# A change to a kernel

A Trainium2 kernel in Tile for eight cores. Each change is traced through the code before it is run; then its result is given, and at the end why.

## The inputs

From the reference program:

~~~python
kernel_name = 'mk_flamingo_gated_d1_seqx_r8_34ac9a'
~~~

The reference program's inputs, by name, type and shape, before any split over the cores:

~~~text
x: bfloat16 [16, 128, 256]
ctx_2048: bfloat16 [16, 128, 256]
g_xattn: bfloat16 [1]
g_ffn: bfloat16 [1]
L0_xattn_ssm_kernel: bfloat16 [16, 256]
L0_xattn_D: bfloat16 [16]
L0_ffn_w_norm: bfloat16 [256]
L0_ffn_w_router: bfloat16 [256, 32]
L0_ffn_w_gate: bfloat16 [32, 256, 176]
L0_ffn_w_up: bfloat16 [32, 256, 176]
L0_ffn_w_down: bfloat16 [32, 176, 256]
L0_ffn_sw_gate: bfloat16 [256, 704]
L0_ffn_sw_up: bfloat16 [256, 704]
L0_ffn_sw_down: bfloat16 [704, 256]
L0_ffn_w_shared_gate: bfloat16 [256, 1]
~~~

## The kernel

This version passes the check below.

~~~python
from concourse import mybir, bass
from concourse.masks import make_identity
BF = mybir.dt.bfloat16
F32 = mybir.dt.float32
F16 = mybir.dt.float16
U16 = mybir.dt.uint16
U8 = mybir.dt.uint8
I32 = mybir.dt.int32
ALU = mybir.AluOpType
ACT = mybir.ActivationFunctionType
ALL = ("core_a", "core_b", "hbm")
FT = [(0, 128), (128, 128), (256, 128), (384, 128), (512, 128), (640, 64)]
def bc(a, dim, n):
    shp = list(a.shape)
    shp[dim] = n
    return a.broadcast_to(shp)
def input_shard_spec():
    return {
        "x": (None, ALL, None),
        "ctx_2048": (None, ALL, None),
        "L0_xattn_ssm_kernel": (ALL, None),
        "L0_xattn_D": (ALL,),
        "L0_ffn_w_gate": (ALL, None, None),
        "L0_ffn_w_up": (ALL, None, None),
        "L0_ffn_w_down": (ALL, None, None),
    }
def kernel(tc, ins, outs):
    nc = tc.nc
    out = outs[0]
    G = [list(range(8))]
    pid = nc.partition_id()
    def kernel(sb, cp, psum_mm, psum_tr, psum_acc, every, mall, yall, fin):
        v, s, g, te, sy = nc.vector, nc.scalar, nc.gpsimd, nc.tensor, nc.sync
        def T(shape, dt=BF, name=None, pool=sb):
            return pool.tile(shape, dt, name=name)
        def mm(name="mm"):
            return psum_mm.tile([128, 512], F32, name=name, tag="mm")
        def tr(shape, dt, name="tr"):
            return psum_tr.tile(shape, dt, name=name, tag="tr")
        def acc(name="acc"):
            return psum_acc.tile([128, 512], F32, name=name, tag="acc")
        rows = lambda a, t: a[:, :, :].rearrange("b r l -> (b r) l")[t * 128:(t + 1) * 128, :]
        rows2 = lambda a: a[:, :, :].rearrange("b r l -> (b r) l").rearrange("(t p) l -> p t l", t=2)
        kp = nc.dram_tensor("kp", [2, 384], BF)
        ka = kp.ap()
        ctx_sb = T([128, 2, 256], name="ctx_sb")
        x_sb = T([128, 2, 256], name="x_sb")
        wz = T([128, 512], name="wz")
        Dsb = T([128, 2], name="Dsb")
        gg = T([128, 2], name="gg")
        Tk = T([128, 2, 256], name="Tk")
        wr = T([128, 2, 33], name="wr")
        wn = T([128, 2], name="wn")
        swg = T([128, 2, 704], name="swg")
        swu = T([128, 2, 704], name="swu")
        swd = T([128, 6, 256], name="swd")
        wg = T([128, 4, 2, 176], name="wg")
        wu = T([128, 4, 2, 176], name="wu")
        wd = T([88, 4, 2, 256], name="wd")
        dum = T([128, 2], F32, name="dum")
        sy.dma_start(out=ctx_sb[:], in_=rows2(ins["ctx_2048"]))
        s.dma_start(out=ka[:, 128:384], in_=ins["L0_xattn_ssm_kernel"][:, :])
        zer = T([2, 128], name="zer")
        v.memset(zer[:], 0.0)
        sy.dma_start(out=x_sb[:], in_=rows2(ins["x"]))
        sy.dma_start(out=ka[:, 0:128], in_=zer[:])
        sy.dma_start(out=Dsb[:], in_=bc(ins["L0_xattn_D"][:].unsqueeze(0), 0, 128))
        sy.dma_start(out=gg[:, 0:1], in_=bc(ins["g_xattn"][:].unsqueeze(0), 0, 128))
        sy.dma_start(out=gg[:, 1:2], in_=bc(ins["g_ffn"][:].unsqueeze(0), 0, 128))
        sy.dma_start(out=Tk[:], in_=bass.AP(tensor=ka.tensor, offset=ka.offset + 1, ap=[[1, 128], [384, 2], [1, 256]]))
        sy.dma_start(out=wr[:, :, 0:32], in_=ins["L0_ffn_w_router"][:, :].rearrange("(k p) e -> p k e", k=2))
        sy.dma_start(out=wr[:, :, 32:33], in_=ins["L0_ffn_w_shared_gate"][:, :].rearrange("(k p) e -> p k e", k=2))
        sy.dma_start(out=wn[:], in_=ins["L0_ffn_w_norm"][:].rearrange("(k p) -> p k", k=2))
        sy.dma_start(out=swg[:], in_=ins["L0_ffn_sw_gate"][:, :].rearrange("(k p) f -> p k f", k=2))
        sy.dma_start(out=swu[:], in_=ins["L0_ffn_sw_up"][:, :].rearrange("(k p) f -> p k f", k=2))
        sd = ins["L0_ffn_sw_down"]
        sy.dma_start(out=swd[:, 0:5, :], in_=sd[0:640, :].rearrange("(k p) d -> p k d", k=5))
        sy.dma_start(out=swd[0:64, 5, :], in_=sd[640:704, :])
        sy.dma_start(out=wg[:], in_=ins["L0_ffn_w_gate"][:, :, :].rearrange("e (k p) f -> p e k f", k=2))
        sy.dma_start(out=wu[:], in_=ins["L0_ffn_w_up"][:, :, :].rearrange("e (k p) f -> p e k f", k=2))
        sy.dma_start(out=wd[:], in_=ins["L0_ffn_w_down"][:, :, :].rearrange("e (k p) d -> p e k d", k=2))
        v.memset(dum[:], 0.0)
        v.memset(wz[:], 0.0)
        s.activation(dum[:], dum[:], ACT.Tanh)
        ident = T([128, 128], name="ident")
        make_identity(nc, ident[:])
        id32 = T([128, 128], F32, name="id32")
        id16 = T([128, 128], F16, name="id16")
        mhalf = T([128, 2], F32, name="mhalf")
        ones = T([128, 128], name="ones")
        TR = T([128, 128], name="TR")
        Z = T([128, 240], name="Z")
        anti = T([128, 128], name="anti")
        av32 = T([128, 128], F32, name="av32")
        sel = lambda o, i, pat, base, cm: g.affine_select(out=o, in_=i, pattern=pat, compare_op=ALU.is_ge, fill=0.0, base=base, channel_multiplier=cm)
        v.memset(ones[:], 1.0)
        v.memset(av32[:], 1.0 / 256)
        v.memset(anti[:], 0.0)
        v.memset(mhalf[:], -0.5)
        v.tensor_copy(id32[:], ident[:])
        v.tensor_copy(id16[:], ident[:])
        g.affine_select(out=anti[:], in_=anti[:], compare_op=ALU.not_equal, fill=1.0, base=-127, pattern=[[1, 128]], channel_multiplier=1)
        iota16 = T([128, 128, 14], name="iota16")
        g.iota(iota16[:], pattern=[[1, 128], [0, 14]], base=1, channel_multiplier=0, allow_small_or_imprecise_dtypes=True)
        iop = T([128, 1], F32, name="iop")
        g.iota(iop[:], pattern=[[0, 1]], base=1, channel_multiplier=1, allow_small_or_imprecise_dtypes=True)
        rst = T([128, 4, 16], name="rst")
        v.memset(rst[:], 1.0)
        v.memset(rst[:, :, 0:1], 0.0)
        v.memset(Z[:, 0:112], 0.0)
        v.memset(Z[:, 128:240], 1.0)
        def warm(n):
            w = mm("wps")
            for i in range(n):
                te.matmul(w[:], wz[:, 0:128], wz[:], start=True, stop=True)
        warm(4)
        tg = T([128, 2], F32, name="tg")
        crev = T([128, 2, 256], name="crev")
        ca = T([128, 2, 256], name="ca")
        cb = T([128, 2, 256], name="cb")
        kab = [[T([128, 2, 16, 16], name=f"k{w}_{t}") for t in range(2)] for w in range(3)]
        kT2, ka2, kb2 = kab
        for t in range(2):
            c0 = ctx_sb[:, t, 127:128]
            rv = bass.AP(tensor=c0.tensor, offset=c0.offset, ap=[list(c0.ap[0]), [128, 2], [-1, 128]])
            v.tensor_copy(crev[:, t].rearrange("p (a c) -> p a c", a=2), rv)
        v.tensor_scalar(ca[:].bitcast(U16), crev[:].bitcast(U16), 0xFFE0, None, ALU.bitwise_and)
        v.tensor_tensor(cb[:], crev[:], ca[:], ALU.subtract)
        for n, (t, w) in enumerate(((0, 0), (0, 1), (0, 2), (1, 0), (1, 2), (1, 1))):
            pool_, tag_ = ((psum_tr, "tr"), (psum_tr, "tr"), (psum_acc, "acc"), (psum_acc, "acc"), (psum_mm, "mm"), (psum_mm, "mm"))[n]
            pk = pool_.tile([128, 256], BF, name="kT", tag=tag_)
            for lb in range(2):
                te.transpose(pk[:, lb * 128:(lb + 1) * 128], (crev, ca, cb)[w][:, t, lb * 128:(lb + 1) * 128], ident[:])
            src = bc(pk[:].rearrange("p (b j) -> p b j", j=8).unsqueeze(2), 2, 2)
            s.activation(kab[w][t][:].rearrange("p l b (u j) -> p (l b) u j", u=2), src, ACT.Copy, scale=0.25)
            if n == 2:
                s.activation(tg[:], gg[:], ACT.Tanh)
        warm(9)
        st = T([128, 2, 6], F32, name="st")
        mv = T([128, 2, 2], F32, name="mv")
        rt = T([128, 2], F32, name="rt")
        AD = T([128, 2, 128], F16, name="AD")
        for t in range(2):
            v.bn_stats(st[:, t, :], x_sb[:, t, :])
        for t in range(2):
            v.bn_aggr(mv[:, t, :], st[:, t, :])
        v.tensor_scalar(rt[:], mv[:, :, 1], 1e-5, None, ALU.add)
        g.tensor_scalar(AD[:, 0, :], anti[:], Dsb[:, 0:1], None, ALU.mult)
        g.tensor_tensor(rt[:], rt[:], mhalf[:], ALU.pow)
        g.tensor_scalar(AD[:, 1, :], anti[:], Dsb[:, 1:2], None, ALU.mult)
        kv = [[[T([128, 16, 8, 8], F16, name=f"kv{t}{lb}{w}") for w in range(2)] for lb in range(2)] for t in range(2)]
        def mkkv(eng, t, lb, w):
            in0 = bc(kT2[t][:, lb, :, 0:8].unsqueeze(2), 2, 8)
            b0 = (ka2, kb2)[w][t][:, lb, :, 0:8]
            in1 = bass.AP(tensor=b0.tensor, offset=b0.offset, ap=[list(b0.ap[0]), [16, 16], [1, 8], [1, 8]])
            eng.tensor_tensor(kv[t][lb][w][:], in0, in1, ALU.mult)
        TA = T([128, 2, 128], F16, name="TA")
        q = [T([128, 256], F32, name=f"q{t}") for t in range(2)]
        qT2 = [T([128, 2, 16, 16], F32, name=f"qT2_{t}") for t in range(2)]
        pq = [None, None]
        def mkqn(t):
            s.activation(q[t][:], x_sb[:, t, :], ACT.Identity, scale=rt[:, t:t + 1], bias=qb[:, t:t + 1])
        def mkq(t):
            pq[t] = tr([128, 256], F32, "qT")
            for lb in range(2):
                te.transpose(pq[t][:, lb * 128:(lb + 1) * 128], q[t][:, lb * 128:(lb + 1) * 128], id32[:])
            src = bc(pq[t][:].rearrange("p (b j) -> p b j", j=8).unsqueeze(2), 2, 2)
            s.copy(qT2[t][:].rearrange("p l b (u j) -> p (l b) u j", u=2), src)
        qb = T([128, 2], F32, name="qb")
        wnf = T([128, 2], F32, name="wnf")
        mkkv(v, 0, 0, 0)
        mkkv(v, 0, 0, 1)
        v.tensor_scalar(rt[:], rt[:], tg[:, 0:1], 16.0, ALU.mult, ALU.mult)
        v.scalar_tensor_tensor(qb[:], mv[:, :, 0], -1.0, rt[:], ALU.mult, ALU.mult)
        v.tensor_tensor(TA[:], Tk[:, :, 0:128], AD[:], ALU.add)
        mkqn(0)
        mkkv(g, 1, 0, 1)
        mkkv(g, 1, 1, 1)
        mkkv(v, 0, 1, 0)
        mkkv(v, 0, 1, 1)
        mkkv(v, 1, 0, 0)
        v.tensor_scalar(wnf[:], wn[:], (1 + 1e-6) ** -0.5, None, ALU.mult)
        x1T = [acc(f"x1T{t}") for t in range(2)]
        prod = [[T([128, 8, 128], F32, name=f"prod{t}{lo}") for lo in range(2)] for t in range(2)]
        pad = [[T([128, 4, 128], F32, name=f"pad{t}{lo}") for lo in range(2)] for t in range(2)]
        Cs = {}
        def cmm(t, lo, h):
            Cs[t, lo, h] = C = mm("C")
            kvh = lambda lb, w: kv[t][lb][w][:].rearrange("p (b h) d j -> p b h (d j)", h=2)[:, :, h, :]
            Cv = C[:].rearrange("p (b c) -> p b c", b=8)
            terms = [(TA[:, h, :], lo, w) for w in range(2)]
            if lo == 1:
                terms = [(Tk[:, h, 128:256], 0, w) for w in range(2)] + terms
            for i, (st_, lb, w) in enumerate(terms):
                te.matmul(Cv, st_, kvh(lb, w), start=(i == 0), stop=(i == len(terms) - 1))
        def cprod(t, lo, h):
            C = Cs[t, lo, h]
            b0 = qT2[t][:, lo, h, 0:8]
            qv = bass.AP(tensor=b0.tensor, offset=b0.offset, ap=[list(b0.ap[0]), [32, 8], [1, 8], [1, 8]])
            pv = prod[t][lo][:].rearrange("p d (b h j) -> p b h d j", b=8, h=2)[:, :, h]
            v.tensor_tensor(pv, C[:].rearrange("p (b d j) -> p b d j", b=8, d=8), qv, ALU.mult)
        def conv(t, lo, h):
            cmm(t, lo, h)
            cprod(t, lo, h)
        def fold(eng, t, lo, h):
            hv = lambda a: a.rearrange("p d (b h j) -> p d b h j", b=8, h=2)[:, :, :, h]
            eng.tensor_tensor(hv(pad[t][lo][:]), hv(prod[t][lo][:, 0:4]), hv(prod[t][lo][:, 4:8]), ALU.add)
        def fold2(eng, t, lo):
            eng.tensor_tensor(pad[t][lo][:, 0:2], pad[t][lo][:, 0:2], pad[t][lo][:, 2:4], ALU.add)
        def dsum(t, lo):
            if lo == 0:
                for k in range(2):
                    te.matmul(x1T[t][:, k * 128:(k + 1) * 128], x_sb[:, t, k * 128:(k + 1) * 128], ident[:], start=(k == 0), stop=False)
            nd = 4 if (t, lo) == (0, 1) else 2
            for d in range(nd):
                te.matmul(x1T[t][:, lo * 128:(lo + 1) * 128], id32[:], pad[t][lo][:, d, :], start=False, stop=(d == nd - 1 and lo == 1))
        wr32 = T([128, 2, 33], F32, name="wr32")
        wrc = T([128, 2, 33], F32, name="wrc")
        cmm(0, 0, 0)
        mkq(0)
        mkqn(1)
        cmm(0, 0, 1)
        cprod(0, 0, 0)
        fold(g, 0, 0, 0)
        cprod(0, 0, 1)
        fold(g, 0, 0, 1)
        fold2(g, 0, 0)
        mkq(1)
        for k in range(2):
            s.activation(wr32[:, k, :], wr[:, k, :], ACT.Copy, scale=wnf[:, k:k + 1])
        mkkv(v, 1, 1, 0)
        conv(0, 1, 0)
        fold(g, 0, 1, 0)
        conv(0, 1, 1)
        fold(g, 0, 1, 1)
        conv(1, 0, 0)
        fold(g, 1, 0, 0)
        conv(1, 0, 1)
        fold(g, 1, 0, 1)
        fold2(g, 1, 0)
        conv(1, 1, 0)
        conv(1, 1, 1)
        fold(v, 1, 1, 0)
        fold(v, 1, 1, 1)
        fold2(v, 1, 1)
        dsum(0, 0)
        dsum(0, 1)
        wm = tr([128, 512], F32, "wm")
        for k in range(2):
            te.matmul(wm[:, 0:33], av32[:], wr32[:, k, :], start=(k == 0), stop=(k == 1))
        v.tensor_tensor(wrc[:], wr32[:], bc(wm[:, 0:33].unsqueeze(1), 1, 2), ALU.subtract)
        sel(TR[:], ones[:], [[1, 128]], 0, -1)
        v.tensor_copy(Z[:, 112:128], TR[:, bass.ds(pid * 16, 16)])
        x1s = [T([128, 256], F32, name=f"x1s{t}") for t in range(2)]
        xT = [T([128, 256], F32, name=f"xT{t}") for t in range(2)]
        lg = [None, None]
        st2 = T([128, 2, 6], F32, name="st2")
        mv2 = T([128, 2, 2], F32, name="mv2")
        rr = [T([128, 1], F32, name=f"rr{t}") for t in range(2)]
        xh = [T([128, 256], F16, name=f"xh{t}") for t in range(2)]
        m8 = [T([128, 8], F32, name=f"m8_{t}") for t in range(2)]
        nm = [T([128, 1], F32, name=f"nm{t}") for t in range(2)]
        mask = [T([128, 32], name=f"mask{t}") for t in range(2)]
        rp = T([128, 2, 32], F32, name="rp")
        lgs = [T([128, 1], F32, name=f"lgs{t}") for t in range(2)]
        x1 = [None, None]
        def xback(t):
            x1[t] = mm("x1")
            for k in range(2):
                te.transpose(x1[t][:, k * 128:(k + 1) * 128], xT[t][:, k * 128:(k + 1) * 128], id32[:])
        def logits(t):
            lg[t] = tr([128, 512], F32, "lg")
            for k in range(2):
                te.matmul(lg[t][:, 0:33], xT[t][:, k * 128:(k + 1) * 128], wrc[:, k, :], start=(k == 0), stop=(k == 1))
        def stats(t):
            v.bn_stats(st2[:, t, :], x1[t][:, 0:256])
            v.bn_aggr(mv2[:, t, :], st2[:, t, :])
            v.tensor_scalar(rr[t][:], mv2[:, t, 1:2], 1e-11 / (1 + 1e-6), None, ALU.add)
            g.tensor_tensor(rr[t][:], rr[t][:], mhalf[:, 0:1], ALU.pow)
            g.tensor_scalar(nm[t][:], m8[t][:, 0:1], rr[t][:, 0:1], -1.0, ALU.mult, ALU.mult)
        def bcast(dst, src, sem):
            inc = cp.remote_dma_broadcast_einops(dst[:], src[:], remote_sem=cp.sems[sem], repeat="R (b r) l -> S (R r) b l", sizes={"b": 8, "r": 16})
            cp.wait_inc(cp.sems[sem], inc, acquire=[dst[:]])
        def topk(t):
            l32 = lg[t][:, 0:32]
            v.max(m8[t][:], l32)
            v.memset(m8[t][:, 4:8], 3.0e38)
            v.match_replace(rp[:, t, :], m8[t][:], l32, 3.2e38)
            v.tensor_scalar(mask[t][:], rp[:, t, :], 3.1e38, None, ALU.is_ge)
        def norm(t):
            v.tensor_scalar(xh[t][:], x1[t][:, 0:256], mv2[:, t, 0:1], rr[t][:, 0:1], ALU.subtract, ALU.mult)
        ex = T([128, 2, 32], F32, name="ex")
        es = T([128, 2], F32, name="es")
        gs = T([128, 2], F32, name="gs")
        px = [None, None]
        xnT = [T([128, 2, 128], F16, name=f"xnT{t}") for t in range(2)]
        def expo(t):
            s.activation(ex[:, t, :], lg[t][:, 0:32], ACT.Exp, scale=rr[t][:, 0:1], bias=nm[t][:, 0:1], accum_out=es[:, t:t + 1])
            s.copy(lgs[t][:], lg[t][:, 32:33])
        def xntr(t):
            px[t] = psum_acc.tile([128, 2, 128], F16, name="xnTp", tag="acc")
            for k in range(2):
                te.transpose(px[t][:, k, :], xh[t][:, k * 128:(k + 1) * 128], id16[:])
        hs = [[T([128, 2, 128], name=f"hs{t}{fp}") for fp in range(3)] for t in range(2)]
        gu = {}
        def up(t, fp):
            gu[t, fp] = G_ = mm("gu")
            for i in range(2):
                f0, fs = FT[fp * 2 + i]
                for w, wt_ in enumerate((swg, swu)):
                    o = (w * 2 + i) * 128
                    for k in range(2):
                        te.matmul(G_[0:fs, o:o + 128], wt_[:, k, f0:f0 + fs], xnT[t][:, k, :], start=(k == 0), stop=(k == 1))
        def act(t, fp):
            G_ = gu[t, fp]
            sg = sb.tile([128, 256], BF, name="sg", tag="sg", bufs=3)
            hv = hs[t][fp][:].rearrange("p i c -> p (i c)")
            for r0, r1, c1 in ([(0, 128, 256)] if fp < 2 else [(0, 64, 256), (64, 128, 128)]):
                s.activation(sg[r0:r1, 0:c1], G_[r0:r1, 0:c1], ACT.Silu)
            for r0, r1, c1 in ([(0, 128, 256)] if fp < 2 else [(0, 64, 256), (64, 128, 128)]):
                v.tensor_tensor(hv[r0:r1, 0:c1], G_[r0:r1, 256:256 + c1], sg[r0:r1, 0:c1], ALU.mult)
        s.copy(xT[0][:], x1T[0][:, 0:256])
        dsum(1, 0)
        dsum(1, 1)
        s.copy(xT[1][:], x1T[1][:, 0:256])
        logits(0)
        xback(0)
        logits(1)
        xback(1)
        topk(0)
        bcast(mall[0], mask[0], 0)
        topk(1)
        bcast(mall[1], mask[1], 1)
        stats(0)
        stats(1)
        warm(2)
        for t in range(2):
            s.copy(x1s[t][:], x1[t][:, 0:256])
        norm(0)
        bcast(every[0], xh[0], 2)
        xntr(0)
        for k in range(2):
            s.activation(xnT[0][:, k, :], px[0][:, k, :], ACT.Copy, scale=wnf[:, k:k + 1])
        norm(1)
        bcast(every[1], xh[1], 3)
        expo(0)
        expo(1)
        warm(2)
        up(0, 0)
        xntr(1)
        for k in range(2):
            s.activation(xnT[1][:, k, :], px[1][:, k, :], ACT.Copy, scale=wnf[:, k:k + 1])
        s.activation(dum[:], dum[:], ACT.Silu)
        M2 = T([128, 4, 16], name="M2")
        I2 = T([128, 4, 16], name="I2")
        for t in range(2):
            v.tensor_copy(M2[:, :, t * 8:(t + 1) * 8], mall[t][:, :, bass.ds(pid * 4, 4)].rearrange("p b e -> p e b"))
        fl = lambda a: a[:].rearrange("p a b -> p (a b)")
        v.tensor_tensor_scan(fl(I2), fl(rst), fl(M2), 0.0, ALU.mult, ALU.add)
        pw = T([128, 2, 4, 8, 2], name="pw")
        pp = tr([128, 512], F32, "pp")
        pos = pp[:, 0:64].rearrange("p (e b) -> p e b", b=16)
        te.matmul(pos, TR[:], M2[:], start=True, stop=False)
        te.matmul(pos[:, :, 1:16], ones[:], I2[:, :, 0:15], start=False, stop=True)
        posx = T([128, 16, 4], name="posx")
        v.scalar_tensor_tensor(posx[:].rearrange("p b e -> p e b"), pos, 200.0, M2[:], ALU.min, ALU.mult)
        po = tr([128, 512], F32, "po")
        for t in range(2):
            for b in range(8):
                te.matmul(po[:, t * 32:t * 32 + 32], Z[:, 112 - 16 * b:240 - 16 * b], mall[t][:, b, :], start=(t == 0 and b == 0), stop=False)
        for b in range(8):
            te.matmul(po[:, 32:64], ones[:], mall[0][:, b, :], start=False, stop=(b == 7))
        Pt = {}
        xe_ps = [None, None]
        xeT = [[T([128, 2, 128], F16, name=f"xeT{ep}{k}") for k in range(2)] for ep in range(2)]
        def mkP(ep, b0, b1):
            Pt[ep, b0] = P = T([128, 128, b1 - b0, 2], name=f"P{ep}_{b0}")
            in0 = bc(posx[:, b0:b1, ep * 2:ep * 2 + 2].unsqueeze(1), 1, 128)
            v.tensor_tensor(P[:], in0, iota16[:].rearrange("p s (a e) -> p s a e", e=2)[:, :, 0:b1 - b0, :], ALU.is_equal)
            for b in range(b0, b1):
                Pt[ep, b] = P[:, :, b - b0, :]
        def gather(ep, b0, b1):
            if b0 == 0:
                xe_ps[ep] = mm(f"xe{ep}")
            for b in range(b0, b1):
                for k in range(2):
                    te.matmul(xe_ps[ep][:, k * 256:(k + 1) * 256].rearrange("p (s e) -> p s e", e=2), every[b // 8][:, b % 8, k * 128:(k + 1) * 128], Pt[ep, b], start=(b == 0 and k == 0), stop=(b == 12 and k == 1))
        def rest():
            with tc.If(need < 128):
                for ep in range(2):
                    mkP(ep, 13, 16)
                for ep in range(2):
                    gather(ep, 13, 16)
        def xevac(ep):
            s.activation(xeT[ep][0][:], xe_ps[ep][:, 0:256].rearrange("p (s e) -> p e s", e=2), ACT.Copy, scale=wnf[:, 0:1])
            v.tensor_scalar(xeT[ep][1][:], xe_ps[ep][:, 256:512].rearrange("p (s e) -> p e s", e=2), wnf[:, 1:2], None, ALU.mult)
        re_ = lambda a: a.rearrange("p (R e) -> p R e", e=4)
        v.reciprocal(es[:], es[:])
        for t in range(2):
            v.tensor_scalar(pw[:, 1, :, :, t].rearrange("p e R -> p R e"), ex[:, t, :].rearrange("p (R e) -> p R e", e=4), es[:, t:t + 1], tg[:, 1:2], ALU.mult, ALU.mult)
        for t in range(2):
            v.scalar_tensor_tensor(pw[:, 0, :, :, t].rearrange("p e R -> p R e"), re_(po[:, t * 32:t * 32 + 32]), 200.0, re_(mask[t][:]), ALU.min, ALU.mult)
        mkP(0, 0, 4)
        cnt = T([128, 1], I32, name="cnt")
        v.tensor_reduce(cnt[96:128, :], pos[96:128, :, 12], axis=mybir.AxisListType.X, op=ALU.min)
        up(0, 1)
        pT_ps = tr([128, 128], BF, "pT")
        te.transpose(pT_ps[:], pw[:].rearrange("p i e R t -> p (i e R t)"), ident[:])
        pT8 = T([64, 128], U8, name="pT8")
        wT = T([128, 128], name="wT")
        s.copy(pT8[:], pT_ps[0:64, :])
        s.copy(wT[64:128, :], pT_ps[64:128, :])
        pd = nc.dram_tensor("pd", [64, 128], U8)
        wdr = nc.dram_tensor("wdr", [64, 128], BF)
        pda, wda = pd.ap(), wdr.ap()
        sy.dma_start(out=pda[:, :], in_=pT8[:])
        s.dma_start(out=wda[:, :], in_=wT[64:128, :])
        pB, wB = [None] * 4, [None] * 4
        def rowload(dst, a, e):
            w = dst is wB
            dst[e] = sb.tile([128, 8, 2, 128], BF if w else U8, name="wB" if w else "pB", tag="wB" if w else "pB", bufs=3)
            sy.dma_start(out=dst[e][:].rearrange("p R t k -> p (R t k)"), in_=bass.AP(tensor=a.tensor, offset=a.offset + e * 2048, ap=[[0, 128], [1, 2048]]))
        for dst, a, e in ((pB, pda, 0), (pB, pda, 3), (wB, wda, 0), (wB, wda, 3), (pB, pda, 1), (wB, wda, 1)):
            rowload(dst, a, e)
        mkP(0, 4, 9)
        mkP(0, 9, 13)
        act(0, 0)
        mkP(1, 0, 1)
        up(0, 2)
        gather(0, 0, 12)
        gather(1, 0, 1)
        need = nc.values_load(cnt[127:128, 0:1], engines=[mybir.EngineType.PE, mybir.EngineType.DVE])
        rest()
        act(0, 1)
        mkP(1, 1, 7)
        act(0, 2)
        gather(0, 12, 13)
        xevac(0)
        mkP(1, 7, 13)
        up(1, 0)
        up(1, 1)
        r1 = T([128, 2], F32, name="r1")
        b1 = T([128, 2], F32, name="b1")
        b2 = T([128, 2], F32, name="b2")
        gl = T([128, 2], F32, name="gl")
        base = [T([128, 256], F32, name=f"base{t}") for t in range(2)]
        g.tensor_scalar(r1[:], mv2[:, :, 1], 1e-5, None, ALU.add)
        g.tensor_tensor(r1[:], r1[:], mhalf[:], ALU.pow)
        g.tensor_scalar(b1[:], r1[:], tg[:, 1:2], None, ALU.mult)
        g.tensor_tensor(b2[:], b1[:], mv2[:, :, 0], ALU.mult)
        g.tensor_scalar(b2[:], b2[:], -1.0, None, ALU.mult)
        g.tensor_scalar(b1[:], b1[:], 1.0, None, ALU.add)
        for t in range(2):
            g.tensor_scalar(gl[:, t:t + 1], lgs[t][:], rr[t][:, 0:1], None, ALU.mult)
        s.activation(gs[:], gl[:], ACT.Tanh, scale=0.5)
        g.tensor_scalar(gs[:], gs[:], 0.5, 0.5, ALU.mult, ALU.add)
        g.tensor_scalar(gs[:], gs[:], tg[:, 1:2], None, ALU.mult)
        y = [T([128, 256], name=f"y{e}") for e in range(4)]
        incy = [None] * 4
        gue = [None] * 4
        he = [None] * 4
        shp = [acc(f"shp{t}") for t in range(2)]
        def sdown(t):
            for fi, (f0, fs) in enumerate(FT):
                te.matmul(shp[t][:, 0:256], hs[t][fi // 2][0:fs, fi % 2, :], swd[0:fs, fi, :], start=(fi == 0), stop=(fi == 5))
        def addbase(t):
            v.scalar_tensor_tensor(base[t][:], shp[t][:, 0:256], gs[:, t:t + 1], base[t][:], ALU.mult, ALU.add)
        def eup(e):
            gue[e] = mm("gue")
            for w, wt_ in enumerate((wg, wu)):
                for ft in range(2):
                    for k in range(2):
                        o = (w * 2 + ft) * 128
                        te.matmul(gue[e][0:88, o:o + 128], wt_[:, e, k, ft * 88:(ft + 1) * 88], xeT[e // 2][k][:, e % 2, :], start=(k == 0), stop=(k == 1))
        def eact(e):
            sge = sb.tile([88, 256], BF, name="sge", tag="sge", bufs=2)
            he[e] = sb.tile([88, 256], BF, name="he", tag="he", bufs=2)
            s.activation(sge[:], gue[e][0:88, 0:256], ACT.Silu)
            v.tensor_tensor(he[e][:], gue[e][0:88, 256:512], sge[:], ALU.mult)
        def edown(e):
            yp = mm("yp")
            for ft in range(2):
                te.matmul(yp[:, 0:256], he[e][:, ft * 128:(ft + 1) * 128], wd[:, e, ft, :], start=(ft == 0), stop=(ft == 1))
            s.copy(y[e][:], yp[:, 0:256])
            incy[e] = cp.remote_dma_broadcast_einops(yall[e][:], y[e][:], remote_sem=cp.sems[4 + e], repeat="R p f -> S p R f")
            cp.wait_inc(cp.sems[4 + e], incy[e], acquire=[yall[e][:]])
        PT = [T([128, 8, 2, 128], name=f"PT{e}") for e in range(4)]
        def mkPT(e, part=0):
            if e < 3:
                v.scalar_tensor_tensor(PT[e][:], pB[e][:], iop[:, 0:1], wB[e][:], ALU.is_equal, ALU.mult)
            elif part == 0:
                g.tensor_scalar(PT[e][:], pB[e][:], iop[:, 0:1], None, ALU.is_equal)
            else:
                g.tensor_tensor(PT[e][:], PT[e][:], wB[e][:], ALU.mult)
        def combine(e, t):
            for R in range(8):
                te.matmul(op[t][:, 0:256], PT[e][:, R, t, :], yall[e][:, R, :], start=(e == 0 and R == 0), stop=(e == 3 and R == 7))
        def finish(t):
            res = T([128, 256], name=f"res{t}")
            v.tensor_tensor(res[:], op[t][:, 0:256], base[t][:], ALU.add)
            incf = cp.remote_dma_broadcast_einops(fin[t][:], res[:], remote_sem=cp.sems[8 + t], repeat="R (b r) l -> S (R r) b l", sizes={"b": 8, "r": 16})
            cp.wait_inc(cp.sems[8 + t], incf, acquire=[fin[t][:]])
            sy.dma_start(out=out[t * 8:(t + 1) * 8, :, :].rearrange("b p l -> p b l"), in_=fin[t][:])
        eup(0)
        eact(0)
        act(1, 0)
        act(1, 1)
        gather(1, 1, 7)
        mkPT(0)
        rowload(pB, pda, 2)
        rowload(wB, wda, 2)
        eup(1)
        eact(1)
        gather(1, 7, 13)
        mkPT(3, 0)
        edown(0)
        edown(1)
        mkPT(3, 1)
        xevac(1)
        up(1, 2)
        mkPT(1)
        eup(2)
        eact(2)
        eup(3)
        eact(3)
        act(1, 2)
        mkPT(2)
        sdown(0)
        op = [tr([128, 512], F32, f"op{t}") for t in range(2)]
        combine(0, 0)
        edown(2)
        edown(3)
        for t in range(2):
            s.activation(base[t][:], x1s[t][:], ACT.Identity, scale=b1[:, t:t + 1], bias=b2[:, t:t + 1])
        addbase(0)
        combine(0, 1)
        combine(1, 0)
        combine(1, 1)
        sdown(1)
        addbase(1)
        combine(2, 0)
        combine(3, 0)
        finish(0)
        combine(2, 1)
        combine(3, 1)
        finish(1)
    with tc.sbuf_pool(name="sb", bufs=1) as sb, tc.psum_pool(name="pmm", bufs=4) as psum_mm, tc.psum_pool(name="ptr", bufs=2) as psum_tr, tc.psum_pool(name="pacc", bufs=2) as psum_acc:
        every = [sb.tile([128, 8, 256], F16, name=f"every{t}") for t in range(2)]
        mall = [sb.tile([128, 8, 32], BF, name=f"mall{t}") for t in range(2)]
        yall = [sb.tile([128, 8, 256], BF, name=f"yall{e}") for e in range(4)]
        fin = [sb.tile([128, 8, 256], BF, name=f"fin{t}") for t in range(2)]
        with tc.collective(replica_groups=G, shared_outs=[a[:] for a in every + mall + yall + fin], sems=10) as cp:
            with tc.manual_schedule():
                kernel(sb, cp, psum_mm, psum_tr, psum_acc, every, mall, yall, fin)
~~~

## The check

Each version is built for the chip and then run in the instruction-level simulator with its race detector on. The run must end, and the outputs must be finite and agree with the reference within bounds. A version can fail by a data race, a semaphore race, a deadlock, NaN or inf, wrong values, a read of memory that it has not written, or a refusal by the build. The simulator fills memory that was never written with NaN and refuses most reads of bytes that still belong to an earlier tile. Tile gives a tile its slot at its first write; tiles of one tag take their slots in the order in which the code first writes them, while other ready work may be reordered; a deadlock over slots is found when the kernel is built. The race detector takes semaphore waits and drains, with what follows from them, as order. Queue order serves between TensorE's matmuls and transposes, except in the row-tile case below; on another engine it does not order a compute instruction's write after an earlier compute instruction's read, whatever the distance. It also counts as data races, when nothing orders them, two engines on one PSUM bank and 32-partition quadrant, reads included; two matmuls from different row tiles of one tiling mode into one bank and quadrant; and two Pool instructions in which different Q7 cores both read or both write the same 16 partitions, the cores being counted from each operand's start partition. A wait on an engine's compute instruction covers its earlier compute instructions. Most reads of SBUF or PSUM bytes last written under another tensor's name are refused, padding included.

## Change 1, to the kernel above

~~~diff
--- before.py
+++ after.py
@@ -135,7 +135,7 @@
             s.activation(kab[w][t][:].rearrange("p l b (u j) -> p (l b) u j", u=2), src, ACT.Copy, scale=0.25)
             if n == 2:
                 s.activation(tg[:], gg[:], ACT.Tanh)
-        warm(9)
+        warm(7)
         st = T([128, 2, 6], F32, name="st")
         mv = T([128, 2, 2], F32, name="mv")
         rt = T([128, 2], F32, name="rt")
@@ -208,12 +208,12 @@
         def fold2(eng, t, lo):
             eng.tensor_tensor(pad[t][lo][:, 0:2], pad[t][lo][:, 0:2], pad[t][lo][:, 2:4], ALU.add)
         def dsum(t, lo):
-            if lo == 0:
+            if (t, lo) in ((0, 0), (1, 1)):
                 for k in range(2):
                     te.matmul(x1T[t][:, k * 128:(k + 1) * 128], x_sb[:, t, k * 128:(k + 1) * 128], ident[:], start=(k == 0), stop=False)
             nd = 4 if (t, lo) == (0, 1) else 2
             for d in range(nd):
-                te.matmul(x1T[t][:, lo * 128:(lo + 1) * 128], id32[:], pad[t][lo][:, d, :], start=False, stop=(d == nd - 1 and lo == 1))
+                te.matmul(x1T[t][:, lo * 128:(lo + 1) * 128], id32[:], pad[t][lo][:, d, :], start=False, stop=(d == nd - 1 and lo != t))
         wr32 = T([128, 2, 33], F32, name="wr32")
         wrc = T([128, 2, 33], F32, name="wrc")
         cmm(0, 0, 0)
@@ -225,13 +225,15 @@
         cprod(0, 0, 1)
         fold(g, 0, 0, 1)
         fold2(g, 0, 0)
-        mkq(1)
         for k in range(2):
             s.activation(wr32[:, k, :], wr[:, k, :], ACT.Copy, scale=wnf[:, k:k + 1])
         mkkv(v, 1, 1, 0)
-        conv(0, 1, 0)
+        cmm(0, 1, 0)
+        cmm(0, 1, 1)
+        mkq(1)
+        cprod(0, 1, 0)
         fold(g, 0, 1, 0)
-        conv(0, 1, 1)
+        cprod(0, 1, 1)
         fold(g, 0, 1, 1)
         conv(1, 0, 0)
         fold(g, 1, 0, 0)
@@ -277,7 +279,6 @@
             v.bn_aggr(mv2[:, t, :], st2[:, t, :])
             v.tensor_scalar(rr[t][:], mv2[:, t, 1:2], 1e-11 / (1 + 1e-6), None, ALU.add)
             g.tensor_tensor(rr[t][:], rr[t][:], mhalf[:, 0:1], ALU.pow)
-            g.tensor_scalar(nm[t][:], m8[t][:, 0:1], rr[t][:, 0:1], -1.0, ALU.mult, ALU.mult)
         def bcast(dst, src, sem):
             inc = cp.remote_dma_broadcast_einops(dst[:], src[:], remote_sem=cp.sems[sem], repeat="R (b r) l -> S (R r) b l", sizes={"b": 8, "r": 16})
             cp.wait_inc(cp.sems[sem], inc, acquire=[dst[:]])
@@ -298,7 +299,7 @@
             s.activation(ex[:, t, :], lg[t][:, 0:32], ACT.Exp, scale=rr[t][:, 0:1], bias=nm[t][:, 0:1], accum_out=es[:, t:t + 1])
             s.copy(lgs[t][:], lg[t][:, 32:33])
         def xntr(t):
-            px[t] = psum_acc.tile([128, 2, 128], F16, name="xnTp", tag="acc")
+            px[t] = psum_mm.tile([128, 2, 128], F16, name="xnTp", tag="mm")
             for k in range(2):
                 te.transpose(px[t][:, k, :], xh[t][:, k * 128:(k + 1) * 128], id16[:])
         hs = [[T([128, 2, 128], name=f"hs{t}{fp}") for fp in range(3)] for t in range(2)]
@@ -320,8 +321,8 @@
             for r0, r1, c1 in ([(0, 128, 256)] if fp < 2 else [(0, 64, 256), (64, 128, 128)]):
                 v.tensor_tensor(hv[r0:r1, 0:c1], G_[r0:r1, 256:256 + c1], sg[r0:r1, 0:c1], ALU.mult)
         s.copy(xT[0][:], x1T[0][:, 0:256])
+        dsum(1, 1)
         dsum(1, 0)
-        dsum(1, 1)
         s.copy(xT[1][:], x1T[1][:, 0:256])
         logits(0)
         xback(0)
@@ -333,43 +334,42 @@
         bcast(mall[1], mask[1], 1)
         stats(0)
         stats(1)
-        warm(2)
-        for t in range(2):
+        for t in range(2):
+            g.tensor_scalar(nm[t][:], m8[t][:, 0:1], rr[t][:, 0:1], -1.0, ALU.mult, ALU.mult)
             s.copy(x1s[t][:], x1[t][:, 0:256])
+        warm(5)
         norm(0)
         bcast(every[0], xh[0], 2)
-        xntr(0)
-        for k in range(2):
-            s.activation(xnT[0][:, k, :], px[0][:, k, :], ACT.Copy, scale=wnf[:, k:k + 1])
-        norm(1)
-        bcast(every[1], xh[1], 3)
-        expo(0)
-        expo(1)
-        warm(2)
-        up(0, 0)
-        xntr(1)
-        for k in range(2):
-            s.activation(xnT[1][:, k, :], px[1][:, k, :], ACT.Copy, scale=wnf[:, k:k + 1])
-        s.activation(dum[:], dum[:], ACT.Silu)
         M2 = T([128, 4, 16], name="M2")
         I2 = T([128, 4, 16], name="I2")
         for t in range(2):
             v.tensor_copy(M2[:, :, t * 8:(t + 1) * 8], mall[t][:, :, bass.ds(pid * 4, 4)].rearrange("p b e -> p e b"))
         fl = lambda a: a[:].rearrange("p a b -> p (a b)")
         v.tensor_tensor_scan(fl(I2), fl(rst), fl(M2), 0.0, ALU.mult, ALU.add)
+        norm(1)
+        bcast(every[1], xh[1], 3)
         pw = T([128, 2, 4, 8, 2], name="pw")
-        pp = tr([128, 512], F32, "pp")
+        po = acc("po")
+        for t in range(2):
+            for b in range(8):
+                te.matmul(po[:, t * 32:t * 32 + 32], Z[:, 112 - 16 * b:240 - 16 * b], mall[t][:, b, :], start=(t == 0 and b == 0), stop=False)
+        for b in range(8):
+            te.matmul(po[:, 32:64], ones[:], mall[0][:, b, :], start=False, stop=(b == 7))
+        pp = acc("pp")
         pos = pp[:, 0:64].rearrange("p (e b) -> p e b", b=16)
         te.matmul(pos, TR[:], M2[:], start=True, stop=False)
         te.matmul(pos[:, :, 1:16], ones[:], I2[:, :, 0:15], start=False, stop=True)
         posx = T([128, 16, 4], name="posx")
         v.scalar_tensor_tensor(posx[:].rearrange("p b e -> p e b"), pos, 200.0, M2[:], ALU.min, ALU.mult)
-        po = tr([128, 512], F32, "po")
-        for t in range(2):
-            for b in range(8):
-                te.matmul(po[:, t * 32:t * 32 + 32], Z[:, 112 - 16 * b:240 - 16 * b], mall[t][:, b, :], start=(t == 0 and b == 0), stop=False)
-        for b in range(8):
-            te.matmul(po[:, 32:64], ones[:], mall[0][:, b, :], start=False, stop=(b == 7))
+        xntr(0)
+        for k in range(2):
+            s.activation(xnT[0][:, k, :], px[0][:, k, :], ACT.Copy, scale=wnf[:, k:k + 1])
+        expo(0)
+        expo(1)
+        up(0, 0)
+        xntr(1)
+        for k in range(2):
+            s.activation(xnT[1][:, k, :], px[1][:, k, :], ACT.Copy, scale=wnf[:, k:k + 1])
         Pt = {}
         xe_ps = [None, None]
         xeT = [[T([128, 2, 128], F16, name=f"xeT{ep}{k}") for k in range(2)] for ep in range(2)]
@@ -415,6 +415,7 @@
         pda, wda = pd.ap(), wdr.ap()
         sy.dma_start(out=pda[:, :], in_=pT8[:])
         s.dma_start(out=wda[:, :], in_=wT[64:128, :])
+        s.activation(dum[:], dum[:], ACT.Silu)
         pB, wB = [None] * 4, [None] * 4
         def rowload(dst, a, e):
             w = dst is wB
~~~

### Trace

1. The hunks, in order.
 - `warm(9)` becomes `warm(7)`: one `mm` tile, never read.
 - `dsum`: the start group moves to (0,0) and (1,1), and the stop condition becomes `lo != t`; banks `x1T[0]` and `x1T[1]`.
 - `mkq(1)` moves behind `cmm(0,1,0)` and `cmm(0,1,1)`; conv(0,1,*) is split into cmm and cprod. Tags `tr`, `mm`.
 - The `nm` write leaves `stats` for a later loop.
 - `xntr` takes its tile from `mm` in place of `acc`.
 - The dsum(1,·) calls are swapped.
 - `warm(2)` twice becomes `warm(5)` once; M2, I2, po, pp and posx move ahead of xntr and expo; `po` and `pp` go from `tr` to `acc`; norm(1) and its broadcast come after the scan.
 - The Silu on `dum` moves to after the two DRAM stores.

2. dsum by hand. For t=0 the call (0,0) issues k=0 with start on columns 0:128, then k=1 without start on 128:256. The Trainium skill's PSUM page says that a first-flag matmul clears the written-bits of the whole 2 KiB bank, so k=1 overwrites and sets its bits. The two `pad[0][0]` terms then add into 0:128, and the four `pad[0][1]` terms into 128:256, with stop at d=3, lo=1. For t=1 the calls are now `dsum(1, 1)` and `dsum(1, 0)`. (1,1) seeds both halves and adds pad d=0,1 into 128:256. (1,0) finds its seeded bits set, adds d=0,1 into 0:128, and stops at d=1, since 0 != 1. Had only the calls been swapped, (1,0) would have cleared the bits of the finished half; the changed condition prevents that. The sums are the same four terms as before.

3. Are the pads ready in that order? `fold2(v, 1, 1)` and `fold2(g, 1, 0)` both precede `dsum(0, 0)` in the code, so each pad has a writer before its reader. For (1,0) and (1,1), planes 0:2 hold the full fold. For (0,1) all four planes are read, as fold2 is never called there.

4. `mkq(1)` later: `qT2[1]` is first read by `conv(1, 0, 0)`, which stays after it. `q[1]` comes from `mkqn(1)`, earlier on ScalarE. The split cmm/cprod leaves two C tiles open at once. Taking `mm` tiles in first-write order on slots a–d: wps4 a, kT b, kT c, wps7 d, C000 a, C001 b, C010 c, C011 d, C100 a, C101 b, C110 c, C111 d. C010 needs kT's Copy and C011 needs wps7's matmuls, all earlier. C100 needs cprod(0,0,0), earlier on VectorE. `Cs[t, lo, h]` keys the tiles, so neither cprod takes the wrong one. `kv[0][1][*]`, read by cmm(0,1,*), is written by the mkkv calls well above. No circular wait.

5. `mm` after that: x1_0 a, x1_1 b, wps5 c, xnTp0 d, then in first-write order gu00, xnTp1, gu01, gu02, xe0, xe1, gu10, gu11, gue0.
 - Can TensorE stand at xnTp0 waiting for something behind it? Slot d was C111; cprod(1,1,1) is earlier.
 - gu00 finds a slot: wps5 is never read, and x1_0's readers, bn_stats(0), the x1s copy and `norm(0)`, are all ahead in code and none needs gu00.
 - xnTp1's transposes read xh[1] from `norm(1)`, which sits after the M2 copies and scan; those need the mask exchange and no later TensorE work.
 - gu02 needs xnTp0's two ACT copies; xe0 needs xnTp1's copies; xe1 needs `act(0, 0)`, printed before `up(0, 2)`; gu10 and gu11 need act(0,1) and act(0,2), both printed before `up(1, 0)`; gue0 needs `xevac(0)`.
 Every release precedes its taker.

6. `acc` has two slots: kT, kT, x1T0, x1T1, po, pp, shp0, shp1. po waits for `s.copy(xT[0][:], ...)` and pp for the xT[1] copy. shp0 waits for po's readers, the two `pw[:, 0...]` instructions; shp1 for posx and the cnt reduce. All come before `sdown(0)`. Calling `acc` for shp earlier takes no slot before its first write.
 `tr` loses two tiles: kT, kT, qT0, qT1, wm, lg0, lg1, pT, op0, op1. wm needs qT0's copy, lg0 needs qT1's copy, lg1 needs the wrc subtraction. pT takes lg0's slot after topk(0) and expo(0), which come earlier than pT; op0 waits for lg1's readers and op1 for pT's two ScalarE copies. This closes too.

7. Contents of the relocated banks. po: start at t=0, b=0 clears the bank; t=1, b=0 writes 32:64 where the bits are clear, hence overwrites; the later ones-matmuls add. pp: start covers all 64 columns before the second matmul adds into 1:16. Readers touch only 0:64. xnTp is F16 [128, 2, 128], 512 bytes per partition in one bank; two transposes of even, unit-step runs fill it before the ScalarE copies. Nothing stale is read in any of the three.

8. po and pp have separate banks, and the xnTp tiles do not sit beside them. `x1[t]` is read by VectorE statistics, the ScalarE copy and VectorE norm, on one bank; these are accesses to a named tile whose bank-level order Tile adds, and the x1s copies keep their place between stats and norm. xnTp is read by ScalarE only, after both transposes.

9. The moved `nm`: `g.tensor_scalar(nm[t][:], m8[t][:, 0:1], rr[t][:, 0:1], ...)` runs after both pow instructions. m8 column 0 comes from `v.max`; columns 4:8 are overwritten but column 0 is not. expo reads nm later. It is an SBUF-only operation, legal on GpSimd, starting at partition 0 as its neighbours do, so each core stays on its own partitions.

10. Exchanges. The broadcasts still go out as sems 0, 1, 2, 3, each with its own wait and target. M2 and po read `mall` after both `wait_inc` calls. norm(1) now sits behind the M2 reads, so every core needs all masks before sending every[1]; masks are sent before any core's M2, so no core waits on a peer that waits on it. `every[1]` is first read at b=8 in gather(0,0,12), later. `Z[:, 112:128]` and `TR` are written far above po.

11. Order of expo and pw: es is filled by `expo` before `v.reciprocal(es[:], es[:])`; mask and po precede the pw writes. The Silu dummy still precedes act(0,0); it only affects table loading, and `dum` is written at the top.

12. Weighing: no step leaves a fault. The riskiest new access is the (1,0) accumulation into `x1T[1]` after (1,1); it is closed by `if (t, lo) in ((0, 0), (1, 1)):`. The next risk is xnTp in `mm`, closed by `act(0, 0)` standing before `up(0, 2)` and by the ACT copies of px. The forecast is a pass.

Verdict before the run: it passes the check (chance of passing: 88 in 100).

### Result

The version passed the check.

## Why change 1 passed

A near version deadlocked:

~~~text
concourse.bass_interp.DeadlockException: Deadlock detected!
Tile po_469 (needed by I-470, InstMatmult from kernel.py::355) is waiting for a slot of tag 'tr' of pool 'ptr' (bufs=2); all of that tag's slots are held by lg_415, lg_421.
If the tiles on a line above must be live at the same time, raise bufs= for their tag or give some of them another tag.
Core 0, ins I-471, InstMatmult from kernel.py::355 deadlocked waiting for instruction I-470, InstMatmult from kernel.py::355 to start in instruction I-471
Core 0, ins I-472, InstMatmult from kernel.py::355 deadlocked waiting for instruction I-471, InstMatmult from kernel.py::355 to start in instruction I-472
[cut]
~~~

From that version to this one:

~~~diff
--- before.py
+++ after.py
@@ -300,5 +300,5 @@
             s.copy(lgs[t][:], lg[t][:, 32:33])
         def xntr(t):
-            px[t] = psum_acc.tile([128, 2, 128], F16, name="xnTp", tag="acc")
+            px[t] = psum_mm.tile([128, 2, 128], F16, name="xnTp", tag="mm")
             for k in range(2):
                 te.transpose(px[t][:, k, :], xh[t][:, k * 128:(k + 1) * 128], id16[:])
@@ -350,5 +350,5 @@
         bcast(every[1], xh[1], 3)
         pw = T([128, 2, 4, 8, 2], name="pw")
-        po = tr([128, 512], F32, "po")
+        po = acc("po")
         for t in range(2):
             for b in range(8):
@@ -356,5 +356,5 @@
         for b in range(8):
             te.matmul(po[:, 32:64], ones[:], mall[0][:, b, :], start=False, stop=(b == 7))
-        pp = tr([128, 512], F32, "pp")
+        pp = acc("pp")
         pos = pp[:, 0:64].rearrange("p (e b) -> p e b", b=16)
         te.matmul(pos, TR[:], M2[:], start=True, stop=False)
~~~

The place that could most easily have broken is the slot for `po`. This change writes `po` and `pp` before `xntr(0)`, `expo(0)`, `expo(1)` and `up(0, 0)`. `lg[0]` and `lg[1]` hold both slots of tag `tr` until `s.copy(lgs[t][:], lg[t][:, 32:33])` in `expo` has read them, and expo now stands after the `po` matmuls. The line that keeps this right is `po = acc("po")`, with `pp = acc("pp")` beside it: those slots were `x1T[0]` and `x1T[1]`, whose last readers, the two `s.copy(xT[...])` lines, come earlier.

The near version kept `po = tr([128, 512], F32, "po")`. Its message says that po_469 waits for a slot of `tr` (bufs=2) held by lg_415 and lg_421. The later matmuls I-471 and I-472 wait behind I-470. The release needs expo, which in the code's order stands on ScalarE behind the two `xnT[0]` copies; those read the transposes of `xntr(0)`, which follow `po` on TensorE. The printed part of the message does not show that link; the code does.

`xntr` moved to `mm` in the same step. Left in `acc`, xnTp would have followed `po` and `pp` there, needing the pw, posx and cnt reads first; not run. The deciding rule, from the check and the message: a tag's tiles take slots in first-write order, and a full tag waits for a release.

On a chip. No chip run of this version is shown, and a pass in the simulator leaves that open.

The trace in hindsight. The forecast was right. Steps 5 and 6 decided it: the takers they traced in `mm` (no further than gue0), `acc` and `tr` were matched with an earlier release, and step 6 noted that `tr` "loses two tiles". Step 6 did not say why that move was needed: with `po` in `tr`, lg0 would be released only in expo, behind po. Step 12 named the dsum order and xnTp as the riskiest places and passed over `po`. Step 2 miscounts in "the same four terms": each half sums its seed and two pad planes, or four planes for (0,1); the terms are unchanged all the same.

Step 10's "M2 and po read `mall` after both `wait_inc` calls" is true of the code's order but leaves out what holds the reads: as called here, wait_inc itself executes nothing, and the reads wait for the count because `acquire=[dst[:]]` names the buffer. The pass settles for the simulator the doubts on dsum order and masks.

To carry over. When a change moves a PSUM tile's first write ahead of the last readers of its tag's current holders, list those holders and check that their releasing reads do not wait for work behind the new writer; if they do, raise `bufs=` for the tag, give some of the tiles another tag, or keep the first write behind those reads.
